# A change to a kernel

A Trainium2 kernel in Tile for eight cores. Each change is traced through the code before it is run; then its result is given, and at the end why.

## The inputs

From the reference program:

~~~python
kernel_name = 'mk_macaron_d1_jaxref_r4_27bbfe'
~~~

The reference program's inputs, by name, type and shape, before any split over the cores:

~~~text
L0_attn_hidden_states: bfloat16 [2, 1024, 512]
L0_attn_Wq: bfloat16 [512, 1024]
L0_attn_Wk: bfloat16 [512, 1024]
L0_attn_Wv: bfloat16 [512, 2048]
L0_attn_Wg: bfloat16 [512, 2048]
L0_attn_Ws: bfloat16 [512, 1024]
L0_attn_Wo: bfloat16 [2048, 512]
L0_attn_g_norm_weight: bfloat16 [128]
L0_ffn_w_router: bfloat16 [2, 512]
L0_ffn_w_fc: bfloat16 [2, 2048, 512]
L0_ffn_w_proj: bfloat16 [2, 512, 2048]
~~~

## The kernel

This version passes the check below.

~~~python
from concourse import mybir
import concourse.bass as bass
F32 = mybir.dt.float32
BF = mybir.dt.bfloat16
I32 = mybir.dt.int32
CAP = 160
AF = mybir.ActivationFunctionType
ALU = mybir.AluOpType
AX = mybir.AxisListType
CORES = ("core_a", "core_b", "hbm")
GROUPS = [list(range(8))]
def input_shard_spec():
    return {
        "L0_attn_hidden_states": ("core_a", None, None),
        "L0_attn_Wq": (None, CORES),
        "L0_attn_Wk": (None, CORES),
        "L0_attn_Wv": (None, CORES),
        "L0_attn_Wg": (None, CORES),
        "L0_attn_Ws": (None, CORES),
    }
def kernel(tc, ins, outs):
    nc = tc.nc
    PS = bass.MemoryType.PSUM
    x_d = ins["L0_attn_hidden_states"]
    out_d = outs[0]
    with (
        tc.sbuf_pool(name="const", bufs=1) as const,
        tc.sbuf_pool(name="wts", bufs=1) as wts,
        tc.sbuf_pool(name="acts", bufs=1) as acts,
        tc.sbuf_pool(name="small", bufs=3) as small,
    ):
        x_sb = acts.tile([128, 2, 512], BF, name="x_sb")
        me = nc.scalar.partition_id()
        x_v = x_d[0, :, :].rearrange("(t q p) d -> q p t d", t=2, q=4)
        nc.scalar.dma_start(out=x_sb[:], in_=x_v[bass.ds(me % 4, 1), :, :, :].rearrange("o p t d -> (o p) t d"))
        wr = const.tile([128, 2, 512], BF, name="wr")
        nc.scalar.dma_start(out=wr[:], in_=ins["L0_ffn_w_router"][:, :].flatten().unsqueeze(0).broadcast_to([128, 1024]).rearrange("p (e d) -> p e d", e=2))
        wfc = [wts.tile([128, 4, 2048], BF, name=f"wfc{e}") for e in range(2)]
        wpj = [wts.tile([128, 16, 512], BF, name=f"wpj{e}") for e in range(2)]
        for e, lo, n in ((0, 0, 512), (0, 512, 512), (0, 1024, 1024), (1, 0, 1024), (1, 1024, 1024)):
            nc.sync.dma_start_transpose(wfc[e][:, :, lo:lo + n], ins["L0_ffn_w_fc"][e, lo:lo + n, :])
        for e, dh, lo, n in ((0, 0, 0, 2048), (1, 0, 0, 2048), (0, 1, 0, 2048), (1, 1, 0, 1024), (1, 1, 1024, 1024)):
            nc.sync.dma_start_transpose(wpj[e][:, lo // 128:(lo + n) // 128, dh * 256:dh * 256 + 256], ins["L0_ffn_w_proj"][e, dh * 256:dh * 256 + 256, lo:lo + n])
        gw_b = const.tile([128, 1], BF, name="gw_b")
        nc.scalar.dma_start(out=gw_b[:], in_=ins["L0_attn_g_norm_weight"][:].unsqueeze(1))
        wA = wts.tile([128, 4, 896], BF, name="wA")
        for nm, lo, w in (("Ws", 512, 128), ("Wq", 768, 128), ("Wk", 640, 128), ("Wv", 0, 256), ("Wg", 256, 256)):
            nc.sync.dma_start(out=wA[:, :, lo:lo + w], in_=ins["L0_attn_" + nm][:, :].rearrange("(k p) c -> p k c", p=128))
        wo = wts.tile([128, 16, 512], BF, name="wo")
        nc.sync.dma_start(out=wo[:], in_=ins["L0_attn_Wo"][:, :].rearrange("(k p) c -> p k c", p=128))
        ident = const.tile([128, 128], BF, name="ident")
        ones = const.tile([128, 128], BF, name="ones")
        tri = const.tile([128, 128], BF, name="tri")
        zeros = const.tile([128, 512], BF, name="zeros")
        nc.gpsimd.memset(zeros[:], 0.0)
        mhalf = const.tile([128, 8], F32, name="mhalf")
        nc.vector.memset(ones[:], 1.0)
        nc.vector.memset(mhalf[:], -0.5)
        nc.gpsimd.affine_select(out=tri[:], in_=ones[:], pattern=[[1, 128]], compare_op=ALU.is_ge, fill=0.0, base=0, channel_multiplier=-1)
        nc.gpsimd.affine_select(out=ident[:], in_=tri[:], pattern=[[-1, 128]], compare_op=ALU.is_ge, fill=0.0, base=0, channel_multiplier=1)
        bds = [const.tile([128, 2, 2, 192], BF, name=f"bd{i}") for i in range(2)]
        for t_ in bds:
            nc.gpsimd.memset(t_[:], 0.0)
        mask4 = const.tile([128, 4, 128], BF, name="mask4")
        gw = const.tile([128, 1], F32, name="gw")
        wdiff = const.tile([128, 512], F32, name="wdiff")
        def late_constants():
            for i in range(4):
                nc.gpsimd.tensor_copy(mask4[:, i, :], tri[:])
            nc.gpsimd.tensor_scalar(out=gw[:], in0=gw_b[:], scalar1=0.5, scalar2=None, op0=ALU.mult)
        iota = const.tile([128, 256], BF, name="iota")
        itok = const.tile([128, 2, 2], F32, name="itok")
        wsum = const.tile([128, 1], F32, name="wsum")
        nc.gpsimd.iota(iota[:], pattern=[[1, 256]], base=0, channel_multiplier=0, allow_small_or_imprecise_dtypes=True)
        nc.gpsimd.iota(itok[:, :, 0], pattern=[[128, 2]], base=0, channel_multiplier=1, allow_small_or_imprecise_dtypes=True)
        nc.vector.tensor_scalar(out=itok[:, :, 1], in0=itok[:, :, 0], scalar1=-1.0, scalar2=-768.0, op0=ALU.mult, op1=ALU.add)
        late_constants()
        xnT = [acts.tile([128, 4, 128], BF, name=f"xnT{t}") for t in range(2)]
        mv = acts.tile([128, 2, 2], F32, name="mv")
        nb = acts.tile([128, 2], F32, name="nb")
        rs = acts.tile([128, 2], F32, name="rs")
        dl = acts.tile([128, 2], F32, name="dl")
        dc = acts.tile([128, 2], F32, name="dc")
        m1 = acts.tile([128, 2], BF, name="m1")
        xn = acts.tile([128, 2, 512], BF, name="xn")
        junk = acts.tile([128, 512], BF, name="junk")
        x1 = acts.tile([128, 2, 512], F32, name="x1")
        x2 = acts.tile([128, 2, 512], F32, name="x2")
        def rsqrt(out, in_, n):
            nc.gpsimd.tensor_tensor(out=out, in0=in_, in1=mhalf[:, 0:n], op=ALU.pow)
        def stats(src, t):
            st = small.tile([128, 6], F32, name="st")
            nc.vector.bn_stats(out=st[:], in_=src[:, t, :])
            nc.vector.bn_aggr(out=mv[:, t, :], in_=st[:])
            nc.vector.tensor_scalar(out=nb[:, t:t + 1], in0=mv[:, t, 1:2], scalar1=1e-5, scalar2=None, op0=ALU.add)
            rsqrt(rs[:, t:t + 1], nb[:, t:t + 1], 1)
        def layernorm_T(src, t, psum):
            stats(src, t)
            nc.vector.tensor_scalar(out=xn[:, t, :], in0=src[:, t, :], scalar1=mv[:, t, 0:1], scalar2=rs[:, t:t + 1], op0=ALU.subtract, op1=ALU.mult)
            tp = psum.tile([128, 4, 128], BF, name="tp")
            for k in range(4):
                nc.tensor.transpose(tp[:, k, :], xn[:, t, k * 128:(k + 1) * 128], ident[:])
            if t == 0:
                nc.scalar.copy(xnT[t][:], tp[:])
            else:
                nc.vector.tensor_copy(xnT[t][:], tp[:])
        def route(src, t):
            stats(src, t)
            nc.vector.tensor_tensor_reduce(out=junk[:], in0=src[:, t, :], in1=wdiff[:], scale=1.0, scalar=0.0, op0=ALU.mult, op1=ALU.add, accum_out=dl[:, t:t + 1])
            nc.vector.scalar_tensor_tensor(out=dc[:, t:t + 1], in0=mv[:, t, 0:1], scalar=wsum[:], in1=dl[:, t:t + 1], op0=ALU.mult, op1=ALU.subtract)
            nc.vector.tensor_scalar(out=m1[:, t:t + 1], in0=dc[:, t:t + 1], scalar1=0.0, scalar2=None, op0=ALU.is_lt)
            nc.vector.scalar_tensor_tensor(out=nb[:, t:t + 1], in0=mv[:, t, 0:1], scalar=-1.0, in1=rs[:, t:t + 1], op0=ALU.mult, op1=ALU.mult)
            nc.scalar.activation(xn[:, t, :], src[:, t, :], AF.Identity, scale=rs[:, t:t + 1], bias=nb[:, t:t + 1])
        def ffn(src, dst, done):
            with (
                tc.psum_pool(name="ffn_acc", bufs=1) as pacc,
                tc.sbuf_pool(name="ffn_sb", bufs=2) as fsb,
                tc.sbuf_pool(name="ffn_one", bufs=1) as f1,
            ):
                yT = [pacc.tile([128, 2, 256], F32, name=f"yT{h}") for h in range(2)]
                P = f1.tile([128, 2, 256], BF, name="P")
                PT = f1.tile([128, 2, 256], BF, name="PT")
                pos = f1.tile([128, 2, 3], F32, name="pos")
                cf = f1.tile([128, 2], F32, name="cf")
                over = f1.tile([128, 1], I32, name="over")
                xs = [f1.tile([128, 4, CAP], BF, name=f"xs{e}") for e in range(2)]
                los = (0, 256 - CAP)
                t1 = f1.tile([128, 2], F32, name="t1")
                t2 = f1.tile([128, 1], F32, name="t2")
                def gather_cols(pool, sel, e, lo, n, dstT, act):
                    for t in range(2):
                        nc.vector.tensor_scalar(out=sel[:, t, 0:n], in0=iota[:, lo:lo + n], scalar1=pos[:, t, e:e + 1], scalar2=None, op0=ALU.is_equal)
                    xp = pool.tile([128, 4, 256], F32, name="hp")
                    for k in range(4):
                        for t in range(2):
                            nc.tensor.matmul(xp[:, k, 0:n], xn[:, t, k * 128:(k + 1) * 128], sel[:, t, 0:n], start=(t == 0), stop=(t == 1))
                    if act:
                        nc.scalar.copy(dstT[:, :, 0:n], xp[:, :, 0:n])
                    else:
                        nc.vector.tensor_copy(dstT[:, :, 0:n], xp[:, :, 0:n])
                def up(pool, sb, xs, e, s, n, a):
                    hp = pool.tile([128, 4, 256], F32, name="hp")
                    for m in range(4):
                        for k in range(4):
                            nc.tensor.matmul(hp[:, m, 0:n], wfc[e][:, k, bass.ds(s * 512 + m * 128, 128)], xs[:, k, 0:n], start=(k == 0), stop=(k == 3))
                    hl = sb.tile([128, 4, n], BF, name="hl")
                    h2 = sb.tile([128, 4, n], BF, name="h2")
                    for q in range(2):
                        o = slice(2 * q, 2 * q + 2)
                        nc.scalar.activation(hl[:, o, :], hp[:, o, 0:n], AF.Relu)
                        nc.vector.tensor_add(h2[:, o, :], hp[:, o, 0:n], hl[:, o, :])
                        nc.vector.tensor_mul(a[:, o, :], h2[:, o, :], h2[:, o, :])
                def down(a, e, s, lo, n, half, last=False):
                    for m in range(4):
                        for k in range(2):
                            d = half * 256 + k * 128
                            nc.tensor.matmul(yT[half][:, k, lo:lo + n], wpj[e][:, bass.ds(s * 4 + m, 1), d:d + 128].rearrange("p o d -> p (o d)"), a[:, m, :], start=False, stop=(last and m == 3), skip_group_check=True)
                with (
                    tc.psum_pool(name="ffn_h", bufs=2) as ph,
                    tc.psum_pool(name="ffn_tp", bufs=1) as ptp,
                ):
                    for h in range(2):
                        nc.tensor.matmul(yT[h][:].rearrange("p k s -> p (k s)"), zeros[:, 0:128], zeros[:], start=True, stop=False, skip_group_check=True)
                    cp = ptp.tile([128, 4], F32, name="cp")
                    nc.tensor.matmul(cp[:, 2:3], ones[:], m1[:, 0:1], start=True, stop=False)
                    nc.tensor.matmul(cp[:, 2:3], ones[:], m1[:, 1:2], start=False, stop=True)
                    nc.tensor.matmul(cp[:, 0:1], tri[:], m1[:, 0:1], start=True, stop=True)
                    nc.tensor.matmul(cp[:, 1:2], tri[:], m1[:, 1:2], start=True, stop=False)
                    nc.tensor.matmul(cp[:, 1:2], ones[:], m1[:, 0:1], start=False, stop=True)
                    nc.vector.tensor_scalar(out=t2[:], in0=cp[:, 2:3], scalar1=-128.0, scalar2=None, op0=ALU.add)
                    nc.vector.tensor_mul(t2[:], t2[:], t2[:])
                    nc.vector.tensor_scalar(out=over[:], in0=t2[:], scalar1=float((CAP - 128) ** 2) + 0.5, scalar2=None, op0=ALU.is_gt)
                    nc.vector.tensor_sub(pos[:, :, 2], itok[:, :, 0], cp[:, 0:2])
                    nc.vector.scalar_tensor_tensor(out=pos[:, :, 0], in0=m1[:], scalar=1024.0, in1=pos[:, :, 2], op0=ALU.mult, op1=ALU.add)
                    nc.vector.tensor_mul(t1[:], m1[:], itok[:, :, 1])
                    nc.vector.scalar_tensor_tensor(out=pos[:, :, 1], in0=t1[:], scalar=1024.0, in1=pos[:, :, 2], op0=ALU.add, op1=ALU.add)
                    for e in range(2):
                        sel = fsb.tile([128, 2, CAP], BF, name="sel")
                        gather_cols(ph, sel, e, los[e], CAP, xs[e], e == 0)
                    nc.vector.tensor_tensor(out=pos[:, :, 2], in0=pos[:, :, 0], in1=pos[:, :, 1], op=ALU.min)
                    for t in range(2):
                        nc.vector.tensor_scalar(out=P[:, t, :], in0=iota[:], scalar1=pos[:, t, 2:3], scalar2=None, op0=ALU.is_equal)
                    pt = ptp.tile([128, 2, 256], BF, name="pt")
                    for j in range(2):
                        for t in range(2):
                            nc.tensor.transpose(pt[:, j, t * 128:(t + 1) * 128], P[:, t, j * 128:(j + 1) * 128], ident[:])
                    nc.vector.tensor_copy(PT[:], pt[:])
                    ab = small.tile([128, 2], F32, name="ab")
                    en = small.tile([128, 2], F32, name="en")
                    nc.vector.scalar_tensor_tensor(out=ab[:], in0=dc[:], scalar=-1.0, in1=dc[:], op0=ALU.mult, op1=ALU.min)
                    nc.vector.tensor_mul(ab[:], ab[:], rs[:])
                    nc.scalar.activation(en[:], ab[:], AF.Exp)
                    nc.vector.tensor_scalar(out=cf[:], in0=en[:], scalar1=1.0, scalar2=8.0, op0=ALU.add, op1=ALU.mult)
                    nc.vector.reciprocal(cf[:], cf[:])
                    ov = nc.values_load(over[0:1, 0:1], min_val=0, max_val=1, skip_runtime_bounds_check_because="a comparison gives 0 or 1")
                with tc.If(ov > 0):
                    REST = 256 - CAP
                    with (
                        tc.psum_pool(name="ffr_h", bufs=2) as phr,
                        tc.sbuf_pool(name="ffr_sb", bufs=2) as rsb,
                        tc.sbuf_pool(name="ffr_one", bufs=1) as r1,
                    ):
                        xr = r1.tile([128, 4, REST], BF, name="xr")
                        for e, lo in ((0, CAP), (1, 0)):
                            selr = rsb.tile([128, 2, REST], BF, name="selr")
                            gather_cols(phr, selr, e, lo, REST, xr, True)
                            with tc.For_i(0, 4) as s:
                                ar = rsb.tile([128, 4, REST], BF, name="ar")
                                up(phr, rsb, xr, e, s, REST, ar)
                                for h in range(2):
                                    down(ar, e, s, lo, REST, h)
                a_all = f1.tile([128, 2, 16, CAP], BF, name="a_all")
                with tc.manual_schedule(engines={mybir.EngineType.PE}):
                    with tc.psum_pool(name="ffn_h2", bufs=2) as ph:
                        for e in range(2):
                            for s in range(4):
                                up(ph, fsb, xs[e], e, s, CAP, a_all[:, e, 4 * s:4 * s + 4, :])
                    with tc.psum_pool(name="ffn_y", bufs=1) as py:
                        ysT = [f1.tile([128, 2, 256], BF, name=f"ysT{h}") for h in range(2)]
                        ys = [f1.tile([128, 2, 256], BF, name=f"ys{h}") for h in range(2)]
                        for h in range(2):
                            for e in range(2):
                                for s in range(4):
                                    down(a_all[:, e, 4 * s:4 * s + 4, :], e, s, los[e], CAP, h, e == 1 and s == 3)
                        for h in range(2):
                            for k in range(2):
                                (nc.scalar.copy if k == 0 else nc.vector.tensor_copy)(ysT[h][:, k, :], yT[h][:, k, :])
                            yp = py.tile([128, 2, 256], BF, name=f"yp{h}")
                            for k in range(2):
                                for j in range(2):
                                    nc.tensor.transpose(yp[:, j, k * 128:(k + 1) * 128], ysT[h][:, k, j * 128:(j + 1) * 128], ident[:])
                            nc.scalar.copy(ys[h][:], yp[:])
                            yo = py.tile([128, 2, 256], F32, name=f"yo{h}")
                            for t in range(2):
                                for j in range(2):
                                    nc.tensor.matmul(yo[:, t, :], PT[:, j, t * 128:(t + 1) * 128], ys[h][:, j, :], start=(j == 0), stop=(j == 1))
                                nc.vector.scalar_tensor_tensor(out=dst(t, h), in0=yo[:, t, :], scalar=cf[:, t:t + 1], in1=src[:, t, h * 256:h * 256 + 256], op0=ALU.mult, op1=ALU.add)
                            done(h, py)
        def attention(att, xg, oT, a2a, wo_tile):
            hs = [slice(0, 64), slice(64, 128)]
            E = att.tile([128, 8, 2, 128], BF, name="E")
            ET = att.tile([128, 8, 2, 128], BF, name="ET")
            rz = att.tile([128, 8, 256], F32, name="rz")
            rzb = att.tile([128, 8, 256], BF, name="rzb")
            def xtile(c, b, k):
                return xg[c // 4][:, b * 4 + c % 4, k, :]
            def xpair(c2, b, k):
                r = b * 4 + (c2 % 2) * 2
                return xg[c2 // 2][:, r:r + 2, k, :]
            with (
                tc.psum_pool(name="pp", bufs=2) as pp,
                tc.psum_pool(name="pset", bufs=2) as pset,
                tc.psum_pool(name="pa", bufs=1) as pa,
                tc.sbuf_pool(name="w2", bufs=2) as w2,
                tc.sbuf_pool(name="pr", bufs=2) as pr,
                tc.sbuf_pool(name="s4", bufs=4) as s4,
            ):
                P, S = {}, {}
                ecum = [att.tile([128, 256], F32, name=f"ecum{i}") for i in range(2)]
                zs = {}
                def front_s(c2):
                    sp = pp.tile([128, 2, 2, 128], F32, name="ps")
                    for c in (2 * c2, 2 * c2 + 1):
                        for b in range(2):
                            for k in range(4):
                                nc.tensor.matmul(sp[:, c % 2, b, :], xtile(c, b, k), wA[:, k, 512:640], start=(k == 0), stop=(k == 3))
                    sc_ = w2.tile([128, 512], F32, name="sc_")
                    nc.vector.tensor_scalar(out=sc_[:], in0=sp[:].rearrange("p c b f -> p (c b f)"), scalar1=32.0, scalar2=-32.0, op0=ALU.min, op1=ALU.max)
                    nc.scalar.activation(E[:, 2 * c2:2 * c2 + 2, :, :].rearrange("p c b f -> p (c b f)"), sc_[:], AF.Exp)
                def front_z(c2):
                    if c2 % 2 == 0:
                        zs[c2 // 2] = pset.tile([128, 2, 512], F32, name="set")
                    zp = zs[c2 // 2][:, c2 % 2, :].rearrange("p (c f) -> p c f", c=2)
                    tp = pa.tile([128, 2, 2, 128], BF, name="ov")
                    for c in (2 * c2, 2 * c2 + 1):
                        Ec = E[:, c, :, :].rearrange("p b f -> p (b f)")
                        nc.tensor.matmul(zp[:, c % 2, :], tri[:], Ec, start=True, stop=(c == 0))
                        if c > 0:
                            Ep = E[:, c - 1, :, :].rearrange("p b f -> p (b f)")
                            if c == 1:
                                nc.vector.tensor_copy(ecum[1][:], Ep)
                                eb_ap = Ep
                            else:
                                eb = w2.tile([128, 256], BF, name="eb")
                                nc.vector.tensor_add(ecum[c % 2][:], ecum[(c - 1) % 2][:], Ep)
                                nc.vector.tensor_copy(eb[:], ecum[c % 2][:])
                                eb_ap = eb[:]
                            nc.tensor.matmul(zp[:, c % 2, :], ones[:], eb_ap, start=False, stop=True)
                        for b in range(2):
                            nc.tensor.transpose(tp[:, c % 2, b, :], E[:, c, b, :], ident[:])
                    nc.vector.tensor_copy(ET[:, 2 * c2:2 * c2 + 2, :, :], tp[:])
                def inverses():
                    for g in range(2):
                        nc.scalar.activation(rz[:, 4 * g:4 * g + 4, :].rearrange("p c f -> p (c f)"), zs[g][:].rearrange("p c f -> p (c f)"), AF.Ln)
                    for g in range(2):
                        nc.scalar.activation(rz[:, 4 * g:4 * g + 4, :], rz[:, 4 * g:4 * g + 4, :], AF.Exp, scale=-1.0)
                        nc.gpsimd.tensor_copy(rzb[:, 4 * g:4 * g + 4, :], rz[:, 4 * g:4 * g + 4, :])
                stp = pa.tile([128, 512], F32, name="stp")[:, 0:384].rearrange("p (b f) -> p b f", b=2)
                mask_h = mask4[:].rearrange("p (h b) t -> p h (b t)", h=2)
                def proj_qk(c2, early=False):
                    qT = pr.tile([128, 2, 2, 128], BF, name="qT")
                    kT = pr.tile([128, 2, 2, 128], BF, name="kT")
                    for dst, lo, sc in ((qT, 768, 0.125), (kT, 640, 1.0)):
                        ps = pp.tile([128, 2, 256], F32, name="ps")
                        for b in range(2):
                            for k in range(4):
                                nc.tensor.matmul(ps[:, b, :], wA[:, k, lo:lo + 128], xpair(c2, b, k), start=(k == 0), stop=(k == 3))
                        o_ap, i_ap = dst[:].rearrange("p c b t -> p b c t"), ps[:].rearrange("p b (c t) -> p b c t", c=2)
                        if early:
                            nc.vector.tensor_scalar(out=o_ap, in0=i_ap, scalar1=sc, scalar2=None, op0=ALU.mult)
                        else:
                            nc.scalar.activation(o_ap, i_ap, AF.Copy, scale=sc)
                    P[c2] = (qT, kT)
                def proj_kv(ci, early=False):
                    qT, kT = P[ci // 2]
                    c = ci % 2
                    K = s4.tile([128, 2, 128], BF, name="K")
                    V = s4.tile([128, 2, 256], BF, name="V")
                    tk = pp.tile([128, 2, 128], BF, name="ps")
                    for b in range(2):
                        nc.tensor.transpose(tk[:, b, :], kT[:, c, b, :], ident[:])
                    nc.vector.tensor_copy(K[:], tk[:])
                    ps = pp.tile([128, 2, 256], F32, name="ps")
                    for b in range(2):
                        for k in range(4):
                            nc.tensor.matmul(ps[:, b, :], xtile(ci, b, k), wA[:, k, 0:256], start=(k == 0), stop=(k == 3))
                    if early:
                        nc.vector.tensor_copy(V[:], ps[:])
                    else:
                        nc.scalar.copy(V[:], ps[:])
                    S[ci] = dict(K=K, V=V, q=qT[:, c, :, :], k=kT[:, c, :, :])
                def proj_g(ci):
                    G = s4.tile([128, 2, 256], BF, name="G")
                    ps = pp.tile([128, 2, 256], F32, name="ps")
                    for b in range(2):
                        for k in range(4):
                            nc.tensor.matmul(ps[:, b, :], xtile(ci, b, k), wA[:, k, 256:512], start=(k == 0), stop=(k == 3))
                    th = w2.tile([128, 2, 256], BF, name="th")
                    nc.scalar.activation(th[:], ps[:], AF.Tanh, scale=0.5)
                    nc.vector.scalar_tensor_tensor(out=G[:], in0=th[:], scalar=1.0, in1=ps[:], op0=ALU.add, op1=ALU.mult)
                    S[ci]["G"] = G
                def stage_a(ci):
                    d = S[ci]
                    qc, kc = d["q"], d["k"]
                    if ci > 0:
                        sts = d["sts"] = bds[ci % 2]
                        nc.scalar.copy(sts[0:64, :, 0, :], stp[0:64, :, :])
                        nc.scalar.copy(sts[64:128, :, 1, :], stp[64:128, :, :])
                    ps = d["ps"] = pset.tile([128, 2, 512], F32, name="set")
                    for b in range(2):
                        for h in range(2):
                            nc.tensor.matmul(ps[:, h, b * 128:b * 128 + 128], kc[hs[h], b, :], qc[hs[h], b, :], start=True, stop=True)
                    a1s = w2.tile([128, 4, 128], BF, name="a1s")
                    nc.vector.tensor_mul(a1s[:].rearrange("p (h b) t -> p h (b t)", h=2), ps[:, :, 0:256], mask_h)
                    if ci < 7:
                        for b in range(2):
                            for h in range(2):
                                nc.tensor.matmul(stp[hs[h], b, 0:64], d["K"][:, b, hs[h]], E[:, ci, b, hs[h]], start=(ci == 0 and b == 0), stop=True, skip_group_check=True)
                                nc.tensor.matmul(stp[hs[h], b, 64:192], E[:, ci, b, hs[h]], d["V"][:, b, h * 128:(h + 1) * 128], start=False, stop=True, skip_group_check=True)
                    okp = ps[:, 0, 256:512]
                    for b in range(2):
                        if ci > 0:
                            nc.tensor.matmul(okp[:, b * 128:b * 128 + 128], qc[:, b, :], sts[:, b, :, 0:64], start=True, stop=False, skip_group_check=True)
                        for h in range(2):
                            nc.tensor.matmul(okp[:, b * 128 + h * 64:b * 128 + h * 64 + 64], a1s[:, 2 * h + b, :], E[:, ci, b, hs[h]], start=(ci == 0), stop=True, skip_group_check=True)
                    ok = w2.tile([128, 4, 64], F32, name="ok")
                    nc.vector.tensor_mul(ok[:].rearrange("p i m -> p (i m)"), okp, rz[:, ci, :])
                    mx = s4.tile([128, 4], F32, name="mx")
                    nc.vector.tensor_reduce(out=mx[:], in_=ok[:], axis=AX.X, op=ALU.max)
                    nc.vector.tensor_tensor(out=ok[:], in0=ok[:], in1=mx[:].unsqueeze(2).broadcast_to([128, 4, 64]), op=ALU.subtract)
                    ex = d["ex"] = w2.tile([128, 4, 64], BF, name="ex")
                    nc.scalar.activation(ex[:], ok[:], AF.Exp)
                def stage_b(ci):
                    d = S[ci]
                    ps, ex = d["ps"], d["ex"]
                    u = w2.tile([128, 2, 128], BF, name="u")
                    nc.vector.tensor_mul(u[:].rearrange("p b f -> p (b f)"), ex[:].rearrange("p i m -> p (i m)"), rzb[:, ci, :])
                    tu = ps[:, 1, 256:384].bitcast(BF)
                    for b in range(2):
                        nc.tensor.transpose(tu[:, b * 128:b * 128 + 128], u[:, b, :], ident[:])
                    uT = w2.tile([128, 2, 128], BF, name="uT")
                    nc.vector.tensor_copy(uT[:].rearrange("p b t -> p (b t)"), tu)
                    sm = s4.tile([128, 4], F32, name="sm")
                    nc.vector.reduce_sum(out=sm[:], in_=ex[:], axis=AX.X)
                    for b in range(2):
                        for h in range(2):
                            nc.tensor.matmul(ps[:, h, b * 128:b * 128 + 128], ET[hs[h], ci, b, :], uT[hs[h], b, :], start=True, stop=True)
                    a2s = w2.tile([128, 4, 128], BF, name="a2s")
                    nc.vector.tensor_mul(a2s[:].rearrange("p (h b) t -> p h (b t)", h=2), ps[:, :, 0:256], mask_h)
                    ov = pa.tile([128, 4, 128], F32, name="ov")
                    for b in range(2):
                        if ci > 0:
                            nc.tensor.matmul(ov[:, 2 * b:2 * b + 2, :], uT[:, b, :], d["sts"][:, b, :, 64:192], start=True, stop=False, skip_group_check=True)
                        for h in range(2):
                            nc.tensor.matmul(ov[:, 2 * b + h, :], a2s[:, 2 * h + b, :], d["V"][:, b, h * 128:(h + 1) * 128], start=(ci == 0), stop=True, skip_group_check=True)
                    og = s4.tile([128, 4, 128], BF, name="og")
                    nc.vector.tensor_mul(og[:].rearrange("p i v -> p (i v)"), ov[:].rearrange("p i v -> p (i v)"), d["G"][:].rearrange("p b f -> p (b f)"))
                    ms = s4.tile([128, 4], F32, name="ms")
                    sq = w2.tile([128, 128], BF, name="sq")
                    for i in range(4):
                        nc.scalar.activation(sq[:], ov[:, i, :], AF.Square, accum_out=ms[:, i:i + 1])
                    s2 = s4.tile([128, 4], F32, name="s2")
                    nc.vector.scalar_tensor_tensor(out=s2[:], in0=sm[:], scalar=1e-5, in1=sm[:], op0=ALU.mult, op1=ALU.mult)
                    nc.vector.scalar_tensor_tensor(out=s2[:], in0=ms[:], scalar=1.0 / 128, in1=s2[:], op0=ALU.mult, op1=ALU.add)
                    f = s4.tile([128, 4], F32, name="f")
                    rsqrt(f[:], s2[:], 4)
                    d["og"], d["f"] = og, f
                def stage_c(ci):
                    dg = w2.tile([128, 4, 128], BF, name="dg")
                    to = pp.tile([128, 2, 2, 128], F32, name="ps")
                    for i in range(4):
                        nc.vector.tensor_scalar(out=dg[:, i, :], in0=ident[:], scalar1=S[ci]["f"][:, i:i + 1], scalar2=None, op0=ALU.mult)
                        nc.tensor.matmul(to[:, i // 2, i % 2, :], S[ci]["og"][:, i, :], dg[:, i, :], start=True, stop=True)
                    nc.scalar.activation(oT[ci // 4][:].rearrange("p (b s) h t -> p b s h t", b=2)[:, :, ci % 4, :, :], to[:], AF.Copy, scale=gw[:])
                with tc.manual_schedule(engines={mybir.EngineType.Activation}):
                    front_s(0)
                    front_s(1)
                    front_z(0)
                    front_s(2)
                    front_z(1)
                    front_s(3)
                    front_z(2)
                    front_z(3)
                    inverses()
                    proj_qk(0, True)
                    proj_kv(0, True)
                    proj_kv(1, True)
                    proj_qk(1, True)
                    proj_g(0)
                    proj_g(1)
                for i in range(10):
                    if i < 8:
                        stage_a(i)
                    if 0 <= i - 1 < 8:
                        stage_b(i - 1)
                    if i + 2 < 8:
                        if i % 2 == 0 and i > 0:
                            proj_qk((i + 2) // 2)
                        proj_kv(i + 2)
                        proj_g(i + 2)
                    if i - 2 >= 0:
                        stage_c(i - 2)
                    if i == 5:
                        a2a(0)
                a2a(1)
                wo_tile(0, pa, "stp")
        def body(cc):
            nc.vector.tensor_sub(wdiff[:], wr[:, 1, :], wr[:, 0, :])
            nc.vector.reduce_sum(out=wsum[:], in_=wdiff[:], axis=AX.X)
            for t in range(2):
                route(x_sb, t)
            def send_x(h, psum):
                if h == 0:
                    return
                for t in range(2):
                    layernorm_T(x1, t, psum)
                    inc = cc.remote_dma_broadcast_einops(xg[t][:].rearrange("p r k t -> p r (k t)"), xnT[t][:].rearrange("p k t -> p (k t)"), remote_sem=cc.sems[t], repeat="R p f -> S p R f")
                    cc.wait_inc(cc.sems[t], inc, acquire=[xg[t][:]])
            ffn(x_sb, lambda t, h: x1[:, t, h * 256:h * 256 + 256], send_x)
            def a2a(t):
                inc = cc.remote_dma_broadcast_einops(oR[t][:].rearrange("p r h t -> p r (h t)"), oT[t][:].rearrange("p s h t -> p s (h t)"), remote_sem=cc.sems[2 + t], rearrange="R p S f -> S p R f")
                cc.wait_inc(cc.sems[2 + t], inc, acquire=[oR[t][:]])
            def wo_tile(t, psum, name):
                po = psum.tile([128, 512], F32, name=name)
                for f in range(16):
                    nc.tensor.matmul(po[:], oR[t][:, f // 2, f % 2, :], wo[:, f, :], start=(f == 0), stop=(f == 15))
                nc.vector.tensor_add(x2[:, t, :], x1[:, t, :], po[:])
                route(x2, t)
            with tc.sbuf_pool(name="att", bufs=1) as att:
                attention(att, xg, oT, a2a, wo_tile)
            with tc.psum_pool(name="pwo", bufs=1) as pwo:
                wo_tile(1, pwo, "po")
            def send_y(h, psum):
                inc = cc.remote_dma_broadcast_einops(xg[h][:].rearrange("p r k t -> p r (k t)"), y[h][:].rearrange("p t d -> p (t d)"), remote_sem=cc.sems[4 + h], repeat="R p f -> S p R f")
                cc.wait_inc(cc.sems[4 + h], inc, acquire=[xg[h][:]])
            ffn(x2, lambda t, h: y[h][:, t, :], send_y)
        xg = [acts.tile([128, 8, 4, 128], BF, name=f"xg{t}") for t in range(2)]
        oT = [acts.tile([128, 8, 2, 128], BF, name=f"oT{t}") for t in range(2)]
        oR = [acts.tile([128, 8, 2, 128], BF, name=f"oR{t}") for t in range(2)]
        y = [acts.tile([128, 2, 256], BF, name=f"y{h}") for h in range(2)]
        with tc.collective(replica_groups=GROUPS, shared_outs=[xg[0][:], xg[1][:], oR[0][:], oR[1][:]], sems=6) as cc:
            body(cc)
        o_v = out_d[:, :, :].rearrange("b (t q p) (h d) -> h b t p q d", t=2, q=4, h=2)
        for h in range(2):
            every = xg[h][:].rearrange("p r k t -> p r (k t)").rearrange("p r (t d) -> p r t d", t=2)
            for b in range(2):
                for t in range(2):
                    nc.sync.dma_start(out=o_v[h, b, t], in_=every[:, 4 * b:4 * b + 4, t, :])
~~~

## The check

Each version is built for the chip and then run in the instruction-level simulator with its race detector on. The run must end, and the outputs must be finite and agree with the reference within bounds. A version can fail by a data race, a semaphore race, a deadlock, NaN or inf, wrong values, a read of memory that it has not written, or a refusal by the build. The simulator fills memory that was never written with NaN and refuses most reads of bytes that still belong to an earlier tile. Tile gives a tile its slot at its first write; tiles of one tag take their slots in the order in which the code first writes them, while other ready work may be reordered; a deadlock over slots is found when the kernel is built.

## Change 1, to the kernel above

~~~diff
--- before.py
+++ after.py
@@ -29,12 +29,12 @@
         tc.sbuf_pool(name="acts", bufs=1) as acts,
         tc.sbuf_pool(name="small", bufs=3) as small,
     ):
+        wr = const.tile([128, 2, 512], BF, name="wr")
+        nc.scalar.dma_start(out=wr[:], in_=ins["L0_ffn_w_router"][:, :].flatten().unsqueeze(0).broadcast_to([128, 1024]).rearrange("p (e d) -> p e d", e=2))
         x_sb = acts.tile([128, 2, 512], BF, name="x_sb")
         me = nc.scalar.partition_id()
         x_v = x_d[0, :, :].rearrange("(t q p) d -> q p t d", t=2, q=4)
         nc.scalar.dma_start(out=x_sb[:], in_=x_v[bass.ds(me % 4, 1), :, :, :].rearrange("o p t d -> (o p) t d"))
-        wr = const.tile([128, 2, 512], BF, name="wr")
-        nc.scalar.dma_start(out=wr[:], in_=ins["L0_ffn_w_router"][:, :].flatten().unsqueeze(0).broadcast_to([128, 1024]).rearrange("p (e d) -> p e d", e=2))
         wfc = [wts.tile([128, 4, 2048], BF, name=f"wfc{e}") for e in range(2)]
         wpj = [wts.tile([128, 16, 512], BF, name=f"wpj{e}") for e in range(2)]
         for e, lo, n in ((0, 0, 512), (0, 512, 512), (0, 1024, 1024), (1, 0, 1024), (1, 1024, 1024)):
@@ -88,28 +88,29 @@
         x2 = acts.tile([128, 2, 512], F32, name="x2")
         def rsqrt(out, in_, n):
             nc.gpsimd.tensor_tensor(out=out, in0=in_, in1=mhalf[:, 0:n], op=ALU.pow)
-        def stats(src, t):
-            st = small.tile([128, 6], F32, name="st")
-            nc.vector.bn_stats(out=st[:], in_=src[:, t, :])
-            nc.vector.bn_aggr(out=mv[:, t, :], in_=st[:])
-            nc.vector.tensor_scalar(out=nb[:, t:t + 1], in0=mv[:, t, 1:2], scalar1=1e-5, scalar2=None, op0=ALU.add)
+        def stats(src, t, st=None):
+            if st is None:
+                st = small.tile([128, 6], F32, name="st")[:]
+                nc.vector.bn_stats(out=st, in_=src[:, t, :])
+            nc.vector.bn_aggr(out=mv[:, t, :], in_=st)
+            nc.gpsimd.tensor_scalar(out=nb[:, t:t + 1], in0=mv[:, t, 1:2], scalar1=1e-5, scalar2=None, op0=ALU.add)
             rsqrt(rs[:, t:t + 1], nb[:, t:t + 1], 1)
-        def layernorm_T(src, t, psum):
-            stats(src, t)
+            nc.gpsimd.scalar_tensor_tensor(out=nb[:, t:t + 1], in0=mv[:, t, 0:1], scalar=-1.0, in1=rs[:, t:t + 1], op0=ALU.mult, op1=ALU.mult)
+        def layernorm_T(src, t, psum, st):
+            stats(src, t, st)
             nc.vector.tensor_scalar(out=xn[:, t, :], in0=src[:, t, :], scalar1=mv[:, t, 0:1], scalar2=rs[:, t:t + 1], op0=ALU.subtract, op1=ALU.mult)
-            tp = psum.tile([128, 4, 128], BF, name="tp")
+            tp = psum[:].rearrange("p j (k t) -> p (j k) t", k=2)
             for k in range(4):
                 nc.tensor.transpose(tp[:, k, :], xn[:, t, k * 128:(k + 1) * 128], ident[:])
             if t == 0:
-                nc.scalar.copy(xnT[t][:], tp[:])
+                nc.scalar.copy(xnT[t][:], tp)
             else:
-                nc.vector.tensor_copy(xnT[t][:], tp[:])
+                nc.vector.tensor_copy(xnT[t][:], tp)
         def route(src, t):
             stats(src, t)
             nc.vector.tensor_tensor_reduce(out=junk[:], in0=src[:, t, :], in1=wdiff[:], scale=1.0, scalar=0.0, op0=ALU.mult, op1=ALU.add, accum_out=dl[:, t:t + 1])
             nc.vector.scalar_tensor_tensor(out=dc[:, t:t + 1], in0=mv[:, t, 0:1], scalar=wsum[:], in1=dl[:, t:t + 1], op0=ALU.mult, op1=ALU.subtract)
             nc.vector.tensor_scalar(out=m1[:, t:t + 1], in0=dc[:, t:t + 1], scalar1=0.0, scalar2=None, op0=ALU.is_lt)
-            nc.vector.scalar_tensor_tensor(out=nb[:, t:t + 1], in0=mv[:, t, 0:1], scalar=-1.0, in1=rs[:, t:t + 1], op0=ALU.mult, op1=ALU.mult)
             nc.scalar.activation(xn[:, t, :], src[:, t, :], AF.Identity, scale=rs[:, t:t + 1], bias=nb[:, t:t + 1])
         def ffn(src, dst, done):
             with (
@@ -211,31 +212,39 @@
                                     down(ar, e, s, lo, REST, h)
                 a_all = f1.tile([128, 2, 16, CAP], BF, name="a_all")
                 with tc.manual_schedule(engines={mybir.EngineType.PE}):
-                    with tc.psum_pool(name="ffn_h2", bufs=2) as ph:
+                    with tc.psum_pool(name="ffn_h2", bufs=3) as ph:
                         for e in range(2):
                             for s in range(4):
                                 up(ph, fsb, xs[e], e, s, CAP, a_all[:, e, 4 * s:4 * s + 4, :])
                     with tc.psum_pool(name="ffn_y", bufs=1) as py:
                         ysT = [f1.tile([128, 2, 256], BF, name=f"ysT{h}") for h in range(2)]
                         ys = [f1.tile([128, 2, 256], BF, name=f"ys{h}") for h in range(2)]
-                        for h in range(2):
-                            for e in range(2):
-                                for s in range(4):
-                                    down(a_all[:, e, 4 * s:4 * s + 4, :], e, s, los[e], CAP, h, e == 1 and s == 3)
-                        for h in range(2):
-                            for k in range(2):
-                                (nc.scalar.copy if k == 0 else nc.vector.tensor_copy)(ysT[h][:, k, :], yT[h][:, k, :])
-                            yp = py.tile([128, 2, 256], BF, name=f"yp{h}")
+                        yp = [py.tile([128, 2, 256], BF, name=f"yp{h}") for h in range(2)]
+                        def accumulate(h, es):
+                            for e, s in es:
+                                down(a_all[:, e, 4 * s:4 * s + 4, :], e, s, los[e], CAP, h, e == 1 and s == 3)
+                        def to_slots(h):
+                            nc.scalar.copy(ysT[h][:], yT[h][:])
                             for k in range(2):
                                 for j in range(2):
-                                    nc.tensor.transpose(yp[:, j, k * 128:(k + 1) * 128], ysT[h][:, k, j * 128:(j + 1) * 128], ident[:])
-                            nc.scalar.copy(ys[h][:], yp[:])
-                            yo = py.tile([128, 2, 256], F32, name=f"yo{h}")
+                                    nc.tensor.transpose(yp[h][:, j, k * 128:(k + 1) * 128], ysT[h][:, k, j * 128:(j + 1) * 128], ident[:])
+                            nc.scalar.copy(ys[h][:], yp[h][:])
+                        def unsort(h):
                             for t in range(2):
+                                yo = py.tile([128, 256], F32, name=f"yo{h}{t}")
                                 for j in range(2):
-                                    nc.tensor.matmul(yo[:, t, :], PT[:, j, t * 128:(t + 1) * 128], ys[h][:, j, :], start=(j == 0), stop=(j == 1))
-                                nc.vector.scalar_tensor_tensor(out=dst(t, h), in0=yo[:, t, :], scalar=cf[:, t:t + 1], in1=src[:, t, h * 256:h * 256 + 256], op0=ALU.mult, op1=ALU.add)
-                            done(h, py)
+                                    nc.tensor.matmul(yo[:], PT[:, j, t * 128:(t + 1) * 128], ys[h][:, j, :], start=(j == 0), stop=(j == 1))
+                                nc.vector.scalar_tensor_tensor(out=dst(t, h), in0=yo[:], scalar=cf[:, t:t + 1], in1=src[:, t, h * 256:h * 256 + 256], op0=ALU.mult, op1=ALU.add)
+                            done(h, yp)
+                        blocks = [(e, s) for e in range(2) for s in range(4)]
+                        accumulate(0, blocks)
+                        accumulate(1, blocks[:2])
+                        to_slots(0)
+                        accumulate(1, blocks[2:4])
+                        unsort(0)
+                        accumulate(1, blocks[4:])
+                        to_slots(1)
+                        unsort(1)
         def attention(att, xg, oT, a2a, wo_tile):
             hs = [slice(0, 64), slice(64, 128)]
             E = att.tile([128, 8, 2, 128], BF, name="E")
@@ -446,14 +455,17 @@
                 wo_tile(0, pa, "stp")
         def body(cc):
             nc.vector.tensor_sub(wdiff[:], wr[:, 1, :], wr[:, 0, :])
-            nc.vector.reduce_sum(out=wsum[:], in_=wdiff[:], axis=AX.X)
+            nc.scalar.activation(xn[:, 0, :], wdiff[:], AF.Copy, accum_out=wsum[:])
             for t in range(2):
                 route(x_sb, t)
-            def send_x(h, psum):
+            sts = [const.tile([128, 2, 6], F32, name=f"sts{t}") for t in range(2)]
+            def send_x(h, yp):
+                for t in range(2):
+                    nc.vector.bn_stats(out=sts[t][:, h, :], in_=x1[:, t, h * 256:h * 256 + 256])
                 if h == 0:
                     return
                 for t in range(2):
-                    layernorm_T(x1, t, psum)
+                    layernorm_T(x1, t, yp[t], sts[t][:])
                     inc = cc.remote_dma_broadcast_einops(xg[t][:].rearrange("p r k t -> p r (k t)"), xnT[t][:].rearrange("p k t -> p (k t)"), remote_sem=cc.sems[t], repeat="R p f -> S p R f")
                     cc.wait_inc(cc.sems[t], inc, acquire=[xg[t][:]])
             ffn(x_sb, lambda t, h: x1[:, t, h * 256:h * 256 + 256], send_x)
@@ -470,7 +482,7 @@
                 attention(att, xg, oT, a2a, wo_tile)
             with tc.psum_pool(name="pwo", bufs=1) as pwo:
                 wo_tile(1, pwo, "po")
-            def send_y(h, psum):
+            def send_y(h, yp):
                 inc = cc.remote_dma_broadcast_einops(xg[h][:].rearrange("p r k t -> p r (k t)"), y[h][:].rearrange("p t d -> p (t d)"), remote_sem=cc.sems[4 + h], repeat="R p f -> S p R f")
                 cc.wait_inc(cc.sems[4 + h], inc, acquire=[xg[h][:]])
             ffn(x2, lambda t, h: y[h][:, t, :], send_y)
~~~

### Trace

**1. The diff by hunk.**
- Top: the `wr` load now precedes the `x_sb` load on the ACT queue.
- `stats`: optional ready-made `st`; `nb = var + eps` moves to GpSimd; a GpSimd `scalar_tensor_tensor` writes `nb = -mean*rs`.
- `layernorm_T`: takes `st`; its PSUM target becomes a view of a `yp` tile, and tag `tp` goes. `route` loses its own `nb` line.
- `ffn_h2` goes from `bufs=2` to 3. `yp` is allocated as a list; `yo` splits into `yo{h}{t}`; the halves are interleaved.
- `body`: `wsum` comes from a ScalarE accumulator with throwaway output `xn[:, 0, :]`; `sts[t]` is added to `const`; `send_x` gathers statistics per half.
- `send_y`: parameter renamed only.

**2. Load order.** The two DMAs write disjoint tiles, and `me` is still taken before `x_v[bass.ds(me % 4, 1)...]` uses it. Consumers are ordered by Tile's tracking of those tiles, not by issue order. Nothing turns on the swap.

**3. PSUM in the up phase.** A `yT{h}` is 2·256·4 = 2048 bytes, one bank; two of them make 2 banks. An `hp` is 4·256·4 = 4096 bytes, two banks; three buffers make 6. The sum is 8 of 8. `ffn_h` and `ffn_tp` are closed before `ffn_h2` opens, and the rest-branch pools sit inside the `If`. No matmul output crosses a bank: `hp[:, m, 0:160]` covers bytes 1024m to 1024m+640.

Could the third slot create a slot cycle? Trip 0 fills slot 0, trip 2 slot 2, and trip 3 reuses slot 0 once trip 0's Relu and add have read it. Those need only `hl` and `h2`, two buffers each, freed by the multiply into `a_all`. Trip 7 takes slot 1 after trip 4. No reader of an old `hp` waits on a later matmul, so there is no cycle.

**4. PSUM in the down phase.** `yp0` and `yp1` hold 1024 bytes each and pad to one bank each. `yo00, yo01, yo10, yo11` hold 1024 bytes and take one bank each. That is 6, plus 2 for `yT`: again 8. The banks come from `ffn_h2`, whose last `hp` readers finish without help from the new tiles; PE meets the new writes after the up matmuls in its fixed order.

**5. Interleaved accumulation.** Both `yT` banks are opened by the zero matmul with `start=True` over all 512 columns; every `down` uses `start=False`. The sequence is `accumulate(0, 8 blocks)`, then `accumulate(1, blocks[:2])` = (0,0),(0,1), then `[2:4]` = (0,2),(0,3), then `[4:]` = (1,0)..(1,3). Each block is added once per half.

Could the transposes or the `start=True` matmuls into `yo` clear `yT[1]`'s bits halfway? The Trainium skill's page "PSUM — Partial Sum Buffer" states that a clear reaches only the bank holding the output. `yp0`, `yo00` and `yo01` are other banks than `yT1`, so the partial sum survives.

Does ScalarE collide while it reads `yT[0]` in `nc.scalar.copy(ysT[h][:], yT[h][:])` and PE writes `yT[1]`? The banks differ. The read of `yT[0]` follows its last block by the tile dependency. The copy covers both `k`, replacing the two-engine split, with the same [128,2,256] shapes.

**6. Unsort.** For h=0, t=0: two matmuls into `yo00[:]`, with `PT[:, 0, 0:128]` and `PT[:, 1, 0:128]` against `ys[0][:, j, :]`, start on j=0. Then DVE reads `yo00` while PE may fill `yo01`, now a separate bank. The `scalar_tensor_tensor` has one PSUM tensor input, `yo[:]`; `src` is SBUF and `cf` a pointer scalar. For h=1 the tags are `yo10` and `yo11`. Every tag is written once per pool, so no slot wait arises.

**7. The `yp` view as transpose target.** `yp[t]` is [128,2,256]; `"p j (k t) -> p (j k) t"` with k=2 gives [128,4,128], and strides 256 and 128 merge. `done(h, yp)` passes the list; `layernorm_T(x1, t, yp[t], ...)` passes a tile, on which `psum[:]` is valid. For t=0, transposes overwrite `yp0` after `nc.scalar.copy(ys[0][:], yp[0][:])`, a write-after-read on one tile that Tile orders. For t=1 the earlier reader is the copy to `ys[1]`, already needed by `unsort(1)`. All 512 columns are rewritten before `xnT[t]` is copied out, and the pool is still open.

**8. Split statistics.** `send_x(0)` runs after both `dst(t, 0)` writes: `bn_stats` on `x1[:, t, 0:256]` into `sts[t][:, 0, :]`. `send_x(1)` fills `sts[t][:, 1, :]` from columns 256:512, both t, before `layernorm_T`. `bn_aggr` then reads 12 written values, two records of six over equal counts of 256, which is the full row's mean and variance. Is the [128,2,6] operand accepted as two records? The Trainium skill does not say; the bytes are contiguous, so flattening yields the same twelve values. In `route`, `st` is None and the 512-wide record is used as before.

**9. GpSimd instructions.** `mv`, `rs` and `nb` are all SBUF fp32, so the PSUM ban is not touched. The chain writes `nb = var+1e-5`, reads it in `pow`, then overwrites `nb` with `-mean*rs`. All three work on one column of the same partitions, so each Q7 core reads only what it wrote itself; Tile supplies the waits. `route`'s Identity reads `nb` afterwards, as `rs*x - mean*rs`. In `layernorm_T` the final `nb` is unused. Is the GpSimd `scalar_tensor_tensor` available? The Trainium skill does not list that op for GpSimd, nor forbid it; the operands are elementwise with an immediate. This is a residual risk of refusal, not a finding.

**10. `wsum`.** `activation(xn[:, 0, :], wdiff[:], AF.Copy, accum_out=wsum[:])` has bf16 output and an fp32 accumulator. The skill's "ScalarE activation tables" page says that the accumulator sums the fp32 results along the free dimension, so the bf16 output does not round the sum. `wsum` needs no earlier value: the kernel's Square calls likewise target unseeded `ms` tiles. The throwaway `xn[:, 0, :]` is overwritten by `route(x_sb, 0)` on the same tile before any matmul reads it.

**11. SBUF space.** The peak is in attention. In bytes, with 32-byte padding: `acts` 50368, `wts` 89088, `const` 10656, `small` 288, `att` 22528, `w2` 18944, `pr` 2048, `s4` 14976, total 208896. The two `sts` add 64 each: 209024 against about 212,800. It fits.

**12. Sends.** `send_x` still sends both halves at h=1, on semaphores 0 and 1. `send_y(0)` now precedes `accumulate(1, blocks[4:])`. Can it land in a peer's `xg[0]` too early? It needs `yT[0]` complete, hence every `a_all` block, hence `m1` of both t, hence `wo_tile(1)` and `oR[1]` with all peers' second transfers, which follow their reads of `xg` in the projections. Its wait needs only the peers' own first halves, which depend on nothing later here. Neither a race nor a cycle appears.

**13. Weighing.** No fault was found. The riskiest new access is the reuse of `yp[t]` for the layer-norm transposes, closed by `nc.scalar.copy(ys[h][:], yp[h][:])`, which precedes it as a tracked reader. What remains open is builder acceptance of the GpSimd `scalar_tensor_tensor` and the 3-D `bn_aggr` input. The forecast is that the version builds and agrees with the reference.

Verdict before the run: it passes the check (chance of passing: 86 in 100).

### Result

The version was refused by the build.

~~~text
ValueError: I-194: Engine Pool is invalid for TensorScalarPtr instruction. Must be DVE. A scalar_tensor_tensor runs only on the Vector engine (DVE), and the compiler refuses the program. Use nc.vector.scalar_tensor_tensor
~~~

## Trying a fix

The message names Engine Pool, the TensorScalarPtr instruction and `scalar_tensor_tensor`, which runs only on DVE. Change 1 moved the line that computes `nb = -mean*rs` out of `route`, where it was `nc.vector.scalar_tensor_tensor`, into `stats` as `nc.gpsimd.scalar_tensor_tensor`. Step 9 left this open as a residual risk. It is the only such call on GpSimd: the new `nc.gpsimd.tensor_scalar` has two-immediate-free form with one immediate, like the one for `gw` in the passing kernel, and `pow` is a `tensor_tensor` that was already there. The repair has to supply the same product from a legal engine. Naming `nc.vector` in `stats` does that with one instruction. It leaves the epsilon add on GpSimd and the product inside `stats`, so only the faulty engine choice is undone.

~~~diff
--- before.py
+++ after.py
@@ -96,5 +96,5 @@
             nc.gpsimd.tensor_scalar(out=nb[:, t:t + 1], in0=mv[:, t, 1:2], scalar1=1e-5, scalar2=None, op0=ALU.add)
             rsqrt(rs[:, t:t + 1], nb[:, t:t + 1], 1)
-            nc.gpsimd.scalar_tensor_tensor(out=nb[:, t:t + 1], in0=mv[:, t, 0:1], scalar=-1.0, in1=rs[:, t:t + 1], op0=ALU.mult, op1=ALU.mult)
+            nc.vector.scalar_tensor_tensor(out=nb[:, t:t + 1], in0=mv[:, t, 0:1], scalar=-1.0, in1=rs[:, t:t + 1], op0=ALU.mult, op1=ALU.mult)
         def layernorm_T(src, t, psum, st):
             stats(src, t, st)
~~~

The Vector form has the same operands as the call that built before the change. Its read of `rs` and overwrite of `nb` follow the GpSimd `pow` through tracked dependencies, and no tile or byte is added. A later refusal could still have been hidden, chiefly the [128, 2, 6] input of `bn_aggr` or the Copy with `accum_out`; the PSUM totals come to exactly 8 banks. These risks look small, so a pass is expected. Chance of passing: 88 in 100.

The patched version passed the check.

The run confirms that the Vector form builds and that no second fault lay behind the refusal; the patched version was not run on a chip. The patch cures the fault and gives up only the placing of this one product on GpSimd. The phrase "two-immediate-free form with one immediate" above is garbled: the call for `nb` has one immediate, `scalar1=1e-5`, and `scalar2=None`. No other place needs mending.

## Why change 1 failed

The rule comes from the message: this operation belongs to the Vector engine alone. Engine and operation decide the refusal; the operands, all fp32 `[128, 1]` columns in SBUF, play no part. Before the change the same arithmetic stood in `route` on `nc.vector`, and that choice of engine protected it. The build refuses the failing version, so no program exists and nothing reaches a chip.

The trace in hindsight. Step 9 went wrong. It asked "Is the GpSimd `scalar_tensor_tensor` available?" and then filed it as "a residual risk of refusal, not a finding", on the ground that the operands are elementwise with an immediate. Legality of an operation on an engine was assumed from legal operands. Step 13 again listed the acceptance of this call as open, yet forecast that the version builds; that forecast was false. Step 9 also says that each Q7 core reads only what it wrote itself, but `mv` and `mhalf` are written by the Vector engine; Tile's waits cover those reads, so this did no harm. The printed code gave a warning: every `scalar_tensor_tensor` in the passing kernel is issued from `nc.vector`, while its GpSimd arithmetic uses `tensor_scalar`, `tensor_tensor` and `tensor_copy`. That is a strong sign, though the rule itself comes from the message.

Step 11 has a false number. `pr` holds `qT` and `kT`, 1024 bytes each with two buffers, so 4096 bytes and not 2048. The total is then 210944, or 211072 with `sts`, still below about 212,800, so its conclusion stands. Step 3 lets the multiply into `a_all` free both `hl` and `h2`; it frees `h2`, while the last reader of `hl` is the `tensor_add` before it. Neither reader waits on a later matmul, so the absence of a cycle stands. The doubt about the 3-D `bn_aggr` input, raised in steps 8 and 13, is answered by the patched version, which keeps it and passes.

To carry over. When a change moves an instruction from `nc.vector` to `nc.gpsimd`, check that GpSimd accepts that very operation, beside its operands and memories. A `scalar_tensor_tensor` must stay on the Vector engine.
